# A change to a kernel

A Trainium2 kernel in Tile. Each change is traced through the code before it is run; then its result is given, and at the end why.

## The inputs

The reference program's inputs, by name, type and shape:

~~~text
x: float32 [4, 512, 512]
ctx_512: float32 [4, 512, 128]
L0_xattn_q_norm_w: float32 [512]
L0_xattn_k_norm_w: float32 [128]
L0_xattn_w_out: float32 [512, 512]
L0_ffn_W_router: float32 [512, 8]
L0_ffn_W_gate: float32 [512, 1376]
L0_ffn_W_up: float32 [512, 1376]
L0_ffn_W_down: float32 [1376, 512]
L0_ffn_sA_gate: float32 [512, 8]
L0_ffn_sB_gate: float32 [8, 1376]
L0_ffn_sA_up: float32 [512, 8]
L0_ffn_sB_up: float32 [8, 1376]
L0_ffn_sA_down: float32 [1376, 8]
L0_ffn_sB_down: float32 [8, 512]
L0_ffn_A_gate: float32 [8, 512, 8]
L0_ffn_B_gate: float32 [8, 8, 1376]
L0_ffn_A_up: float32 [8, 512, 8]
L0_ffn_B_up: float32 [8, 8, 1376]
L0_ffn_A_down: float32 [8, 1376, 8]
L0_ffn_B_down: float32 [8, 8, 512]
L0_ffn_expert_bias: float32 [8]
L1_xattn_W_k: float32 [128, 128]
L1_xattn_b_k: float32 [128]
L1_xattn_ln_gamma: float32 [512]
L1_xattn_ln_beta: float32 [512]
L1_ffn_router_w: float32 [64, 512]
L1_ffn_w_gate: float32 [64, 512, 192]
L1_ffn_w_up: float32 [64, 512, 192]
L1_ffn_w_down: float32 [64, 192, 512]
~~~

## The kernel

This version passes the check below. Parts that the changes do not touch are left out, as marked.

~~~python
import math
from contextlib import ExitStack
import concourse.bass as bass
import concourse.tile as tile
from concourse import mybir
from concourse.masks import make_causal_mask, make_identity
from concourse._compat import with_exitstack
F32 = mybir.dt.float32
F32R = mybir.dt.float32r
BF16 = mybir.dt.bfloat16
F16 = mybir.dt.float16
I32 = mybir.dt.int32
AF = mybir.ActivationFunctionType
ALU = mybir.AluOpType
AX = mybir.AxisListType
P = 128
B, T, C = 4, 512, 512
CK = 128
NT = B * T // P
TB = T // P
NC = C // P
NG, NN, HD = 4, 4, 32
NE0, RANK, DFF = 8, 8, 1376
RE = RANK * NE0 + RANK
FCH = [(f, min(P, DFF - f)) for f in range(0, DFF, P)]
NE, TOPK, F, CAP = 64, 8, 192, 128
ROWS = B * T + CAP
TINY = 2.0**-126
XE = C + NE
GROUPS = [(0, 1, 2), (3, 4, 5), (6, 7, 8), (9, 10)]
WA = 104
AHEAD, LEAST = 12, 12
RZ = P - RE
@with_exitstack
def kernel_body(ctx: ExitStack, tc: tile.TileContext, a: dict, out: bass.AP):
    nc = tc.nc
    pool = lambda name, bufs, **kw: tc.tile_pool(name=name, bufs=bufs, **kw)
    PSUM = bass.MemoryType.PSUM
    cst = ctx.enter_context(pool("cst", 1))
    sm = ctx.enter_context(pool("sm", 4))
    dram = ctx.enter_context(pool("dram", 1, space=bass.MemoryType.DRAM))
    ident = cst.tile([P, P], F32, name="ident")
    make_identity(nc, ident)
    nhalf = cst.tile([P, 8], F32, name="nhalf")
    nc.gpsimd.memset(nhalf, -0.5)
    def rpow(dst, src, eps):
        n = src.shape[1]
        e = sm.tile([P, 8], F32, tag="rpow", name="rpow")
        nc.vector.tensor_scalar(e[:, :n], src, eps, None, ALU.add)
        nc.gpsimd.tensor_tensor(dst, e[:, :n], nhalf[:, :n], ALU.pow)
    def moments(src, n=1):
        mv = sm.tile([P, n, 2], F32, tag=f"mv{n}", name="mv")
        for i, s in enumerate(src):
            st = sm.tile([P, 6], F32, tag="st", name="st")
            nc.vector.bn_stats(st, s)
            nc.vector.bn_aggr(mv[:, i, :], st)
        return mv
    def split(hi, lo, src):
        nc.scalar.copy(hi, src)
        nc.vector.tensor_tensor(lo, src, hi.bitcast(F32), ALU.subtract)
    def products(to, left, right, start, stop):
        pairs = ((0, 0), (0, 1), (1, 0))[: 2 * len(left) - 1]
        for k, (m, n) in enumerate(pairs):
            nc.tensor.matmul(to, left[m], right[n], start=start and k == 0, stop=stop and k == len(pairs) - 1)
    def spread(dst, src):
        if dst.shape[1] == 2:
            split(dst[:, 0], dst[:, 1], src)
        else:
            nc.scalar.copy(dst[:, 0], src)
    xd = [dram.tile([P, TB, C], F32, name=f"xd{b}") for b in range(B)]
    wr = ExitStack()
    wp = wr.enter_context(pool("wp", 1))
    at = ExitStack()
    ap = at.enter_context(pool("ap", 1, reuse_waits="tile"))
    pa = at.enter_context(pool("pa", 2, space=PSUM))
    PA_BUFS = {"s": 2, "st": 2, "av": 1, "den": 1, "tr": 2}
    def bank(tag):
        return pa.tile([P, 512], F32, tag=tag, name=f"ps_{tag}", bufs=PA_BUFS[tag])
    mask = ap.tile([P, 512], BF16, name="mask")
    nc.gpsimd.memset(mask[:, : 512 - P], 0.0)
    make_causal_mask(nc, mask[:, 512 - P :], mask_val=-1e30)
    identb = ap.tile([P, P], BF16, name="identb")
    nc.vector.tensor_copy(identb, ident)
    maskT = ap.tile([P, P], BF16, name="maskT")
# ... lines 85 to 88 left out
    sel = ap.tile([P, NG, HD], F32, name="sel")
# ... lines 90 to 92 left out
    rope = ap.tile([P, 2, TB, HD // 2], F32, name="rope")
    nc.sync.dma_start(rope, a["rope"].rearrange("s (i p) d -> p s i d", p=P))
    cos = ap.tile([P, TB, HD], F32, name="cos")
    sin = ap.tile([P, TB, HD], F32, name="sin")
# ... lines 97 to 100 left out
    qw = ap.tile([P, C], F32, name="qw")
    nc.gpsimd.dma_start(qw, a["L0_xattn_q_norm_w"].partition_broadcast(P))
    nc.vector.tensor_scalar(qw, qw, 1.0 / math.sqrt(HD), None, ALU.mult)
    kw = ap.tile([P, CK], F32, name="kw")
    nc.gpsimd.dma_start(kw, a["L0_xattn_k_norm_w"].partition_broadcast(P))
    def roped(dst, src, cs, sn, dims, eng):
        tmp = ap.tile([P, C], F32, tag="rtmp", name="rtmp")
        h2 = HD // 2
        s4 = src.rearrange("p (h s d) -> p h s d", s=2, d=h2)
        t4 = tmp.rearrange("p (h s d) -> p h s d", s=2, d=h2)
        for s in range(2):
            half = slice(s * h2, (s + 1) * h2)
            eng.tensor_tensor(dims(t4[:, :, s, :]), dims(s4[:, :, 1 - s, :]), sn(half), ALU.mult)
        view = lambda t: dims(t.rearrange("p (h d) -> p h d", d=HD))
        nc.vector.tensor_tensor(view(src), view(src), cs(slice(0, HD)), ALU.mult)
        nc.vector.tensor_tensor(dst, src, tmp, ALU.add)
    NH = NG * NN
    K4 = 3 * HD + 2
    state = {}
    k4s = [ap.tile([K4, NG, T], F32R, name=f"k4{i}") for i in range(2)]
    for k4 in k4s:
        nc.vector.memset(k4[3 * HD :].bitcast(F32), 1.0)
    def queries(b):
        eng = nc.gpsimd if b else nc.vector
        rows = slice(b * T, (b + 1) * T)
        x = ap.tile([P, TB, C], F32, tag="x", name="x", bufs=2)
        nc.sync.dma_start(x, a["x"][rows, :].rearrange("(i p) c -> p i c", p=P))
        ct = ap.tile([P, TB, CK], F32, tag="ct", name="ct", bufs=3)
        nc.sync.dma_start(ct, a["ctx_512"][rows, :].rearrange("(i p) c -> p i c", p=P))
        state[b] = {"ct": ct, "k4": k4s[b % 2], "qr": x}
        def keys():
            sq = ap.tile([P, TB, CK], F32, tag="sq", name="sq")
            nc.vector.tensor_tensor(sq, ct, ct, ALU.mult)
            rk = sm.tile([P, TB], F32, tag="rk", name="rk")
# ... lines 135 to 137 left out
            kn = ap.tile([P, TB, CK], F32, tag="sq", name="kn")
# ... lines 139 to 150 left out
        def keys_out():
# ... lines 152 to 155 left out
            kT = ap.tile([P, 2, T], F32R, tag="hl", name="kT", bufs=2)
            split(kT[:, 0], kT[:, 1], tr)
            side = dram.tile([NG, HD, 2, T], F32, tag="qside", name="kside", bufs=3)
# ... lines 159 to 163 left out
        def stats():
            mv = moments([x[:, i, :] for i in range(TB)], TB)
            rstd = sm.tile([P, TB], F32, tag="rstd4", name="rstd4")
            rpow(rstd, mv[:, :, 1], 1e-5)
            fac = sm.tile([P, TB], F32, tag="fac", name="fac")
            nc.vector.tensor_tensor(fac, rstd, rstd, ALU.mult)
            nc.vector.tensor_tensor(fac, fac, mv[:, :, 1], ALU.mult)
            rpow(fac, fac, 1e-5)
            nc.vector.tensor_tensor(fac, fac, rstd, ALU.mult)
            nb = sm.tile([P, TB], F32, tag="nb4", name="nb4")
            nc.vector.scalar_tensor_tensor(nb, mv[:, :, 0], -1.0, fac, ALU.mult, ALU.mult)
            state[b]["fac"], state[b]["nb"] = fac, nb
        def tile_(i):
            fac, nb = state[b]["fac"], state[b]["nb"]
            xq = x[:, i, :]
            nc.scalar.activation(xq, xq, AF.Identity, bias=nb[:, i : i + 1], scale=fac[:, i : i + 1])
            eng.tensor_tensor(xq, xq, qw, ALU.mult)
            roped(
                xq, xq,
                lambda half: cos[:, i, half].unsqueeze(1).to_broadcast([P, NH, half.stop - half.start]),
                lambda half: sin[:, i, half].unsqueeze(1).to_broadcast([P, NH, half.stop - half.start]),
                lambda t: t, eng,
            )
        return [stats, keys] + [lambda i=i: tile_(i) for i in range(TB)] + [keys_out]
    def turned_queries(b, g):
        qr = state[b]["qr"]
        tr = bank("tr")
        for i in range(TB):
            nc.tensor.transpose(tr[:, i * P : (i + 1) * P], qr[:, i, g * P : (g + 1) * P], ident)
        qT = ap.tile([P, 2, T], F32R, tag="hl", name="qT", bufs=2)
        split(qT[:, 0], qT[:, 1], tr)
        q4 = ap.tile([K4, NN, T], F32R, tag="q4", name="q4", bufs=4)
        side = dram.tile([NN, HD, 2, T], F32, tag="qside", name="qside", bufs=3)
        nc.sync.dma_start(side.rearrange("n d s t -> (n d) s t"), qT.bitcast(F32))
        for r, s in enumerate((0, 1, 0)):
            nc.sync.dma_start(q4[r * HD : (r + 1) * HD].bitcast(F32), side[:, :, s, :].rearrange("n d t -> d n t"))
        state[b, g] = {"q4": q4, "m": sm.tile([P, TB, NN], F32, tag="m", name="m"), "pt": {}, "sum": {}}
    def maxima(b, g, u):
# ... lines 202 to 213 left out
        for n, i in parts:
            w = (i + 1) * P
            junk = ap.tile([P, 512], BF16, tag="junk", name="junk", bufs=3)
# ... lines 217 to 221 left out
    def below(b, g):
        st = state[b, g]
        hl = sm.tile([P, TB, 2, NN], F32R, tag="mhl", name="mhl")
# ... lines 225 to 228 left out
        tr = bank("tr")
# ... lines 230 to 232 left out
        mT = ap.tile([2 * NN, T], F32R, tag="mT", name="mT", bufs=2)
# ... lines 234 to 239 left out
    def exponentials(b, g, u):
        st, k4 = state[b, g], state[b]["k4"]
        n = u // 5 * 2
        if u % 5 == 0:
            st["pt"][n // 2] = ap.tile([P, 2, 1280], F32, tag="pt", name="pt", bufs=4)
# ... lines 245 to 259 left out
        if u % 5 in (1, 4):
            tot = ap.tile([P, T - P], F32, tag="sum", name="sum", bufs=5)
            nc.gpsimd.tensor_tensor(tot, pt[:, n % 2, P:T], pt[:, n % 2, T : 2 * T - P], ALU.add)
            st["sum"][n] = tot
    def weighted(b, g, kc):
        st, sb = state[b, g], state[b]
        if kc == 0:
            st["av"] = bank("av")
        for n in range(NN):
            nc.tensor.matmul(
                st["av"][n * HD : (n + 1) * HD, kc * P :], sb["ct"][:, kc, g * HD : (g + 1) * HD],
                st["pt"][n // 2][:, n % 2, koff[kc] : koff[kc] + T - kc * P], start=kc == 0, stop=kc == TB - 1,
            )
        if kc == TB - 1:
            st["avs"] = ap.tile([P, T], F32, tag="avs", name="avs", bufs=4)
            nc.scalar.copy(st["avs"], st["av"])
    def summed(b, g, r):
        st, sb = state[b, g], state[b]
        if g == 0 and r == 0:
            sb["den"] = bank("den")
        lo, hi = r * P, T if r else P
        for n in range(NN):
            pt = st["pt"][n // 2][:, n % 2]
            by = st["sum"][n] if r == 1 else pt[:, koff[r] : koff[r] + hi - lo]
            nc.tensor.matmul(
                sb["den"][n * HD : (n + 1) * HD, lo:hi], sel[:, g, :], by,
                start=g == 0 and r == 0, stop=g == NG - 1 and r == TB - 1,
            )
    def inverses(b):
        sb = state[b]
        den = ap.tile([P, T], F32, tag="sq", name="dens")
        nc.scalar.copy(den, sb["den"])
        tr = bank("tr")
        for i in range(TB):
            nc.tensor.transpose(tr[:, i * P : (i + 1) * P], den[:, i * P : (i + 1) * P], ident)
        sb["inv"] = sm.tile([P, TB, NG, NN], F32, tag="inv", name="inv")
        nc.vector.reciprocal(
            sb["inv"], tr.rearrange("p (i n r) -> p i r n", i=TB, r=HD)[:, :, :NG, :]
        )
        sb["aT"] = ap.tile([P, 2, NG, T], F32R, tag="aT", name="aT")
    def scaled(b, g):
        sb = state[b]
        inv = ap.tile([P, TB, NN, HD], F32, tag="kr", name="inv")
        nc.scalar.copy(inv, sb["inv"][:, :, g, :].unsqueeze(3).to_broadcast([P, TB, NN, HD]))
        tr = bank("tr")
        for i in range(TB):
            nc.tensor.transpose(tr[:, i * P : (i + 1) * P], inv[:, i].rearrange("p n d -> p (n d)"), ident)
        avs = state[b, g]["avs"]
        nc.vector.tensor_tensor(avs, tr, avs, ALU.mult)
        split(sb["aT"][:, 0, g], sb["aT"][:, 1, g], avs)
    def output(b, i):
        aT = state[b]["aT"]
        x = ap.tile([P, C], F32, tag="xr", name="xr", bufs=2)
        nc.sync.dma_start(x, a["x"][b * T + i * P : b * T + (i + 1) * P, :])
        po = bank("tr")
        for g in range(NG):
            products(
                po, [aT[:, s, g, i * P : (i + 1) * P] for s in range(2)], [wo[:, s, g] for s in range(2)],
                g == 0, g == NG - 1,
            )
        nc.vector.tensor_tensor(x, po, x, ALU.add)
        nc.sync.dma_start(xd[b][:, i, :], x)
    A = wp.tile([P, 2, NC, WA + RE], F32R, name="A")
    bd = wp.tile([RE, 2, C], F32R, name="bd")
    def low_ranks():
        for c in range(0, NC, 2):
            raw = ap.tile([P, 2, WA + RE], F32, tag="kr", name="araw")
            nc.gpsimd.memset(raw[:, :, RE:96], 0.0)
            for lo, n, name in ((0, RE, "a_gate"), (96, NE0, "L0_ffn_W_router"), (WA, RE, "a_up")):
                nc.sync.dma_start(
                    raw[:, :, lo : lo + n], a[name][c * P : (c + 2) * P, :].rearrange("(c p) r -> p c r", p=P)
                )
            split(A[:, 0, c : c + 2], A[:, 1, c : c + 2], raw)
        raw = ap.tile([RE, C], F32, tag="kr", name="bdr")
        nc.sync.dma_start(raw, a["b_down"])
        split(bd[:, 0], bd[:, 1], raw)
    wo = ap.tile([P, 2, NG, C], F32R, name="wo")
    def out_weights(g):
        wor = ap.tile([P, C], F32, tag="xr", name="wor", bufs=2)
        nc.sync.dma_start(wor, a["w_out"][g * P : (g + 1) * P, :])
        split(wo[:, 0, g], wo[:, 1, g], wor)
    for part in queries(0):
        part()
    steps = [(b, g) for b in range(B) for g in range(NG)]
    SA = 2
    late, soon = [], []
    turned_queries(*steps[0])
    for k in range(-SA, len(steps) + 4):
# ... lines 348 to 352 left out
        if k == 0:
            low_ranks()
            for g in range(NG):
                out_weights(g)
        for u in range(10):
# ... lines 358 to 379 left out
    at.close()
    l1, l0 = ExitStack(), ExitStack()
    lc = l1.enter_context(pool("lc", 1, side="right", reuse_waits="tile"))
    odd = l1.enter_context(pool("odd", 1, side="right", reuse_waits="tile"))
    even = l0.enter_context(pool("even", 1, side="right", reuse_waits="tile"))
    lp = l0.enter_context(pool("lp", 1, side="right", reuse_waits="tile"))
    ps = ctx.enter_context(pool("ps", 2, space=PSUM, reuse_waits="tile"))
    ff = ExitStack()
    fp = ff.enter_context(pool("fp", 1, reuse_waits="tile"))
    PS_BUFS = {"gu": 3, "zd": 1, "po": 2, "l1": 2}
    def bank(tag):
        return ps.tile([P, 512], F32, tag=tag, name=f"ps_{tag}", bufs=PS_BUFS[tag])
    def transposed(dst, src, tag):
        tr = bank(tag)
        for c in range(NC):
            nc.tensor.transpose(tr[:, c * P : (c + 1) * P], src[:, c * P : (c + 1) * P], ident)
        spread(dst, tr.rearrange("p (c t) -> p c t", t=P))
    eb = fp.tile([P, NE0], F32, name="eb")
    nc.gpsimd.dma_start(eb, a["L0_ffn_expert_bias"].partition_broadcast(P))
    lower = fp.tile([P, NE0, NE0], F32, name="lower")
    nc.gpsimd.memset(lower, 0.0)
    for e in range(1, NE0):
        nc.gpsimd.memset(lower[:, e, :e], 1.0)
    wscr = [dram.tile([P, 2, 2, NC, P], F32R, name=f"wscr{j}") for j in range(len(FCH))]
    bscr = [dram.tile([P, 2, 2, P], F32R, name=f"bscr{j}") for j in range(len(FCH))]
    dscr = [dram.tile([P, 2, C + RE], F32R, name=f"dscr{j}") for j in range(len(FCH))]
    raws = {}
    def raw_tile(j):
        raws[j] = lp.tile([P, TB * XE], F32, tag="xe", name="raw") if j % 2 else lp.tile([P, 2 * NC * T], F32, tag="lT", name="raw")
    def wide(b, j):
        f, n = FCH[j]
        w = fp.tile([P, 2, 2, NC, P], F32R, tag="w", name="w", bufs=2)
        bw = fp.tile([P, 2, 2, P], F32R, tag="bw", name="bw", bufs=2)
        if b == 0:
            raw = raws[j][:, : 2 * NC * P].rearrange("p (k c f) -> p k c f", k=2, c=NC)
            for k, name in enumerate(("L0_ffn_W_gate", "L0_ffn_W_up")):
                nc.sync.dma_start(
                    raw[:, k, :, :n], a[name][:, f : f + n].rearrange("(c p) f -> p c f", p=P)
                )
            for k in range(2):
                split(w[:, 0, k, :, :n], w[:, 1, k, :, :n], raw[:, k, :, :n])
            nc.sync.dma_start(wscr[j].bitcast(F32)[:, :, :, :, :n], w.bitcast(F32)[:, :, :, :, :n])
        else:
            nc.sync.dma_start(w.bitcast(F32)[:, :, :, :, :n], wscr[j].bitcast(F32)[:, :, :, :, :n])
        bwf = bw.bitcast(F32)
        k1 = 2 * RE - RZ
        if b == 0:
            raw = fp.tile([RE, 2, P], F32, tag="braw", name="braw", bufs=2)
            for k, name in enumerate(("b_gate", "b_up")):
                nc.sync.dma_start(raw[:, k, :n], a[name][:, f : f + n])
            split(bw[:RE, :, 0, :n], bw[:RE, :, 1, :n], raw[:, :, :n])
            nc.sync.dma_start(bwf[RE:, :, 0, :n], bwf[:RZ, :, 0, :n])
            nc.sync.dma_start(bwf[RE:k1, :, 1, :n], bwf[RZ:RE, :, 0, :n])
            nc.sync.dma_start(bscr[j].bitcast(F32)[:k1, :, :, :n], bwf[:k1, :, :, :n])
            nc.sync.dma_start(bscr[j].bitcast(F32)[k1:, :, 0, :n], bwf[k1:, :, 0, :n])
        else:
            nc.sync.dma_start(bwf[:k1, :, :, :n], bscr[j].bitcast(F32)[:k1, :, :, :n])
            nc.sync.dma_start(bwf[k1:, :, 0, :n], bscr[j].bitcast(F32)[k1:, :, 0, :n])
        return w, bw
    def down(b, j):
        f, n = FCH[j]
        d = fp.tile([P, 2, C + RE], F32R, tag="d", name="d", bufs=4)
        if b == 0:
            raw = raws[j][:, 2 * NC * P : 2 * NC * P + C + RE]
            nc.sync.dma_start(raw[:n, :C], a["L0_ffn_W_down"][f : f + n, :])
            nc.sync.dma_start(raw[:n, C:], a["a_down"][f : f + n, :])
            split(d[:n, 0], d[:n, 1], raw[:n])
            nc.sync.dma_start(dscr[j].bitcast(F32)[:n], d.bitcast(F32)[:n])
        else:
            nc.sync.dma_start(d.bitcast(F32)[:n], dscr[j].bitcast(F32)[:n])
        return d
    def normed(b):
        x = (odd if b % 2 else even).tile([P, TB, C], F32, tag="x", name="x")
        nc.scalar.dma_start(x, xd[b])
        hT = fp.tile([P, 2, NC, T], F32R, tag="hT", name="hT")
        mv = moments([x[:, i, :] for i in range(TB)], TB)
        r = sm.tile([P, TB], F32, tag="rstd4", name="rstd4")
        rpow(r, mv[:, :, 1], 1e-5)
        for i in range(TB):
            h = lp.tile([P, C], F32, tag="h", name="h", bufs=4)
            nc.vector.tensor_scalar(h, x[:, i, :], mv[:, i, 0:1], r[:, i : i + 1], ALU.subtract, ALU.mult)
            transposed(hT[:, :, :, i * P : (i + 1) * P], h, "l1")
        return x, hT
    def ranks(lgT):
        lg = bank("zd")
        for i in range(TB):
            nc.tensor.transpose(
                lg[:, i * NE0 : (i + 1) * NE0], lgT[96:WA, i * P : (i + 1) * P], ident[96:WA, 96:WA]
            )
        shape = [P, TB * NE0, NE0]
        s = sm.tile([P, TB, NE0], F32, tag="s", name="s")
        nc.scalar.activation(s.rearrange("p i e -> p (i e)"), lg[:, : TB * NE0], AF.Sigmoid)
        bi = sm.tile([P, TB, NE0], F32, tag="bi", name="bi")
        nc.vector.tensor_tensor(bi, s, eb.unsqueeze(1).to_broadcast([P, TB, NE0]), ALU.add)
        gt = fp.tile(shape, F32, tag="gt", name="gt")
        eq = fp.tile(shape, F32, tag="eq", name="eq")
        for i in range(TB):
            rs = slice(i * NE0, (i + 1) * NE0)
            other = bi[:, i, :].unsqueeze(1).to_broadcast([P, NE0, NE0])
            own = bi[:, i, :].unsqueeze(2).to_broadcast([P, NE0, NE0])
            nc.vector.tensor_tensor(gt[:, rs, :], other, own, ALU.is_gt)
            nc.vector.tensor_tensor(eq[:, rs, :], other, own, ALU.is_equal)
            nc.vector.tensor_tensor(eq[:, rs, :], eq[:, rs, :], lower, ALU.mult)
        nc.vector.tensor_tensor(gt, gt, eq, ALU.add)
        w = sm.tile([P, TB, NE0], F32, tag="w", name="w")
        wf = w.rearrange("p i e -> p (i e)")
        nc.vector.tensor_reduce(wf, gt, AX.X, ALU.add)
        nc.vector.scalar_tensor_tensor(
            wf, wf, 1.5, s.rearrange("p i e -> p (i e)"), ALU.is_lt, ALU.mult
        )
        den = sm.tile([P, TB], F32, tag="den", name="den")
        nc.vector.tensor_reduce(den, w, AX.X, ALU.add)
        nc.vector.tensor_scalar(den, den, 1e-8, None, ALU.add)
        nc.vector.reciprocal(den, den)
        we = fp.tile([P, TB, RE], F32, tag="we", name="we")
        nc.gpsimd.memset(we[:, :, RE - RANK :], 1.0 / RANK)
        tr = bank("zd")
        for i in range(TB):
            nc.vector.tensor_scalar(w[:, i, :], w[:, i, :], den[:, i : i + 1], 1.0 / RANK, ALU.mult, ALU.mult)
            nc.vector.tensor_copy(
                we[:, i, : RE - RANK].rearrange("p (e r) -> p e r", r=RANK),
                w[:, i, :].unsqueeze(2).to_broadcast([P, NE0, RANK]),
            )
            nc.tensor.transpose(tr[:RE, i * P : (i + 1) * P], we[:, i, :], ident)
        wT = fp.tile([RE, T], F32, tag="wT", name="wT")
        nc.scalar.copy(wT, tr[:RE, :])
        return wT
    def feed_forward(b, x, hT):
        zs = []
        for lo, hi in ((0, WA), (WA, WA + RE)):
            z = bank("gu")
            for c in range(NC):
                products(
                    z[: hi - lo, :], [A[:, k, c, lo:hi] for k in range(2)], [hT[:, k, c, :] for k in range(2)],
                    c == 0, c == NC - 1,
                )
            zs.append(z)
        lgT = fp.tile([WA, T], F32, tag="lgT", name="lgT")
        nc.scalar.copy(lgT[96:WA, :], zs[0][96:WA, :])
        wT = ranks(lgT)
        z0 = fp.tile([P, 2, T], F32R, tag="z0", name="z0")
        z1 = fp.tile([P, 2, T], F32R, tag="z1", name="z1")
        zl = fp.tile([RE, 2, T], F32R, tag="zl", name="zl")
        for k in range(2):
            zf = fp.tile([RE, T], F32, tag="zf", name="zf")
            nc.vector.tensor_tensor(zf, zs[k][:RE, :], wT, ALU.mult)
            split(z0[:RE, k], zl[:, k], zf)
            nc.scalar.copy(z1[:RE, k], zf)
        nc.scalar.dma_start(z0.bitcast(F32)[RE:], zl.bitcast(F32)[:RZ])
        k1 = 2 * RE - RZ
        nc.scalar.dma_start(z1.bitcast(F32)[RE:k1], zl.bitcast(F32)[RZ:])
        zd = bank("zd")
        last = len(FCH) - 1
        for group in GROUPS:
            hids, ds = {}, {}
            for j in group:
# ... lines 536 to 551 left out
                sg = fp.tile([P, T], F32, tag="sg", name="sg", bufs=2)
                nc.scalar.activation(sg[:n, :], gu[0][:n, :], AF.Silu)
                nc.vector.tensor_tensor(sg[:n, :], gu[1][:n, :], sg[:n, :], ALU.mult)
                hid = fp.tile([P, 2, T], F32R, tag="hid", name="hid", bufs=4)
# ... lines 556 to 561 left out
            if last in group:
                zf = fp.tile([RE, T], F32, tag="zf", name="zf")
                nc.vector.tensor_tensor(zf, zd[:RE, :], wT, ALU.mult)
                zw = fp.tile([RE, 2, T], F32R, tag="zw", name="zw")
                split(zw[:, 0], zw[:, 1], zf)
            for i in range(TB):
                ts = slice(i * P, (i + 1) * P)
                po = bank("po")
                for j in group:
# ... lines 571 to 578 left out
    def loaded(shape, src, name):
        raw = lc.tile(shape, F32, name=name)
        nc.scalar.dma_start(raw, src)
        return raw
    def halves(raw, shape, name):
        t = lc.tile([shape[0], 2] + shape[1:], F32R, name=name)
        split(t[:, 0], t[:, 1], raw)
        return t
# ... lines 587 to 591 left out
    gam = lc.tile([P, T], F32, name="gam")
    nc.gpsimd.dma_start(gam, a["L1_xattn_ln_gamma"].partition_broadcast(P))
    nc.vector.tensor_scalar(gam, gam, -1.0, None, ALU.mult)
    bet = lc.tile([P, T], F32, name="bet")
    nc.gpsimd.dma_start(bet, a["L1_xattn_ln_beta"].partition_broadcast(P))
    nc.vector.tensor_scalar(bet, bet, -1.0, None, ALU.mult)
    def counted(shape, pattern, base, mult, name, dtype=F32):
        i = lp.tile(shape, I32, tag="cnt_i", name="cnt_i")
        nc.gpsimd.iota(i, pattern=pattern, base=base, channel_multiplier=mult)
        t = lc.tile(shape, dtype, name=name)
        nc.vector.tensor_copy(t, i)
        return t
# ... lines 604 to 608 left out
    ones = lc.tile([P, P], BF16, name="ones")
    nc.gpsimd.memset(ones, 1.0)
    upto = lc.tile([P, P], BF16, name="upto")
# ... lines 612 to 614 left out
    count = lc.tile([P, NE], BF16, name="count")
    nc.gpsimd.memset(count, 0.0)
    got = lc.tile([CAP, NE], F32, name="got")
    nc.gpsimd.memset(got, 0.0)
    table = dram.tile([ROWS, XE], F32, name="table")
    zero = lp.tile([P, TB, XE], F32, tag="xe", name="zero")
# ... lines 621 to 623 left out
    def layer1(b, x):
        alone = b == B - 1
        tag = (lambda t: t) if alone else (lambda t: "l1")
        kinds, dtype = (1, F32) if alone else (2, F32R)
# ... lines 628 to 633 left out
        cb = lp.tile([P, TB, CK], F32, tag="cb", name="cb")
        nc.scalar.dma_start(cb, a["ctx_512"][rows, :].rearrange("(i p) c -> p i c", p=P))
        tr = bank("l1")
        for i in range(TB):
            nc.tensor.transpose(tr[:, i * P : (i + 1) * P], cb[:, i, :], ident)
        cT = lp.tile([CK, kinds, T], dtype, tag="cT", name="cT")
# ... lines 640 to 642 left out
        kvf = lp.tile([CK, 1, T], F32, tag="kvf", name="kvf")
        nc.scalar.activation(kvf[:, 0], pk, AF.Identity, bias=bcol)
        kvT = kvf
        if not alone:
            kvT = lp.tile([CK, 2, T], F32R, tag="kvT", name="kvT")
            spread(kvT, kvf[:, 0])
        tr = bank("l1")
        for i in range(TB):
            nc.tensor.transpose(tr[:, i * P : (i + 1) * P], kvf[:, 0, i * P : (i + 1) * P], ident)
        kv = lp.tile([P, kinds, TB, CK], dtype, tag="kv", name="kv")
        spread(kv, tr.rearrange("p (i d) -> p i d", d=CK))
        hT = lp.tile([P, kinds, NC, T], dtype, tag="lT", name="lT")
        oT = lp.tile([CK, kinds, T], dtype, tag="cT", name="oT")
        xe = lp.tile([P, TB, XE], F32, tag="xe", name="xe")
        sims, slots = {}, {}
        def normal(ts, to):
            n = len(ts)
            mv = moments([x[:, i, :] for i in ts], n)
            r = sm.tile([P, n], F32, tag="rstd4", name="rstd4")
            rpow(r, mv[:, :, 1], 1e-5)
            if alone:
                nb = sm.tile([P, n], F32, tag="nb4", name="nb4")
                nc.vector.scalar_tensor_tensor(nb, mv[:, :, 0], -1.0, r, ALU.mult, ALU.mult)
            for k, i in enumerate(ts):
                h = to(i)
                if alone:
                    nc.scalar.activation(
                        h, x[:, i, :], AF.Identity, bias=nb[:, k : k + 1], scale=r[:, k : k + 1]
                    )
                else:
                    nc.vector.tensor_scalar(
                        h, x[:, i, :], mv[:, k, 0:1], r[:, k : k + 1], ALU.subtract, ALU.mult
                    )
                transposed(hT[:, :, :, i * P : (i + 1) * P], h, "l1")
        def rows_in(ts):
            normal(ts, lambda i: lp.tile([P, C], F32, tag="h", name="h", bufs=4))
        def valued(ts):
            po, cs = bank(tag("po")), cols(ts)
            for c in range(NC):
                products(
                    po[:, cs], of_kinds(lambda s: kv[:, s, c]), of_kinds(lambda s: hT[:, s, c, cs]),
                    c == 0, c == NC - 1,
                )
            if alone:
                nc.scalar.mul(oT[:, 0, cs], po[:, cs], C ** -0.5)
            else:
                of = lp.tile([CK, T], F32, tag="kvf", name="of")
                nc.scalar.mul(of, po, C ** -0.5)
                spread(oT, of)
        def compared(ts):
            for i in ts:
                sims[i] = bank(tag("gu"))
                products(
                    sims[i], of_kinds(lambda s: oT[:, s, i * P : (i + 1) * P]), of_kinds(lambda s: kvT[:, s]),
                    True, True,
                )
            return [sims[i] for i in ts]
        def attended(ts):
            for i in range(0, len(ts), 2):
# ... lines 702 to 704 left out
                r = sm.tile([P, n], F32, tag="rstd2", name="rstd2")
                rpow(r, mv[:, :, 1], 1e-6)
                nb = sm.tile([P, n], F32, tag="nb2", name="nb2")
                nc.vector.scalar_tensor_tensor(nb, mv[:, :, 0], -1.0, r, ALU.mult, ALU.mult)
                ss = {}
                for k, i in enumerate(two):
                    ss[i] = s = lp.tile([P, T], F32, tag="h", name="s", bufs=4)
                    nc.scalar.activation(s, sims[i], AF.Identity, bias=nb[:, k : k + 1], scale=r[:, k : k + 1])
                mx = sm.tile([P, n], F32, tag="mx", name="mx")
                tot = sm.tile([P, n], F32, tag="tot", name="tot")
# ... lines 715 to 730 left out
        def rows_out(ts):
            normal(ts, lambda i: xe[:, i, :C])
        def chosen(ts):
# ... lines 734 to 742 left out
            else:
# ... lines 744 to 749 left out
                lgT = lp.tile([NE, T], F32, tag="kvf", name="lgT")
# ... lines 751 to 753 left out
            lg = lg[:, : n * NE].rearrange("p (i e) -> p i e", e=NE)
            wide4 = lambda t: t.unsqueeze(2).to_broadcast([P, n, NE])
            mx = sm.tile([P, n], F32, tag="mx4", name="mx4")
            nc.vector.tensor_reduce(mx, lg, AX.X, ALU.max)
            pe = lp.tile([P, n, NE], F32, tag="pe", name="pe", bufs=2)
            nc.vector.tensor_tensor(pe, lg, wide4(mx), ALU.subtract)
            nc.scalar.activation(pe, pe, AF.Exp)
            tot = sm.tile([P, n], F32, tag="tot4", name="tot4")
            nc.vector.tensor_reduce(tot, pe, AX.X, ALU.add)
            nc.vector.reciprocal(tot, tot)
            nc.vector.tensor_tensor(pe, pe, wide4(tot), ALU.mult)
            nc.vector.scalar_tensor_tensor(pe, pe, TINY, pe, ALU.is_ge, ALU.mult)
            m8 = sm.tile([P, n, TOPK], F32, tag="m8", name="m8")
            rest = lp.tile([P, n, NE], F32, tag="rest", name="rest", bufs=2)
            for i in range(n):
                nc.vector.max(m8[:, i, :], pe[:, i, :])
                nc.vector.match_replace(rest[:, i, :], m8[:, i, :], pe[:, i, :], -1.0)
            ch = lp.tile([P, n, NE], BF16, tag="ch", name="ch", bufs=2)
            nc.vector.tensor_scalar(ch, rest, 0.0, None, ALU.is_lt)
            pos = bank(tag("po"))
            for i in range(n):
                p = pos[:, i * NE : (i + 1) * NE]
# ... lines 776 to 779 left out
            den = sm.tile([P, n], F32, tag="den4", name="den4")
# ... lines 781 to 784 left out
            key = lp.tile([P, n, NE], F32, tag="key", name="key")
# ... lines 786 to 789 left out
            k8 = sm.tile([P, n, TOPK], F32, tag="k8", name="k8")
            for i in range(n):
                nc.vector.max(k8[:, i, :], key[:, i, :])
            e8 = sm.tile([P, n, TOPK], F32, tag="e8", name="e8")
            nc.vector.tensor_scalar(e8, k8, 100.5, 1.0 / 256, ALU.subtract, ALU.mult)
            nc.vector.tensor_scalar(e8, e8, 1.5 * 2.0**23, 1.5 * 2.0**23, ALU.add, ALU.subtract)
            p8 = sm.tile([P, n, TOPK], F32, tag="p8", name="p8")
# ... lines 797 to 805 left out
        def placed(ts):
# ... lines 807 to 810 left out
            for k, i in enumerate(ts):
                of_expert = lp.tile([P, TOPK, NE], F16, tag="of_expert", name="of_expert", bufs=2)
                at_slot = lp.tile([P, TOPK, CAP], F16, tag="at_slot", name="at_slot", bufs=2)
                nc.vector.tensor_tensor(
                    of_expert, e8[:, k, :].unsqueeze(2).to_broadcast([P, TOPK, NE]),
                    iotae.unsqueeze(1).to_broadcast([P, TOPK, NE]), ALU.is_equal,
                )
                nc.scalar.mul(of_expert, of_expert, tok1[:, b * TB + i : b * TB + i + 1])
# ... lines 819 to 832 left out
    FH = F // 2
    def weights(e, after=None):
        g = mw.tile([P, NC, F], F32, tag="g", name="g")
        if after is not None:
            with tc.issue_after(after.ins):
                nc.gpsimd.memset(g[:1, 0, :1], 0.0)
        u = mw.tile([P, NC, F], F32, tag="u", name="u")
        d = mw.tile([FH, 2, C], F32, tag="d", name="d")
        first = nc.sync.dma_start(g, a["L1_ffn_w_gate"][e].rearrange("(p c) f -> p c f", c=NC))
        with tc.issue_after(first.ins):
            nc.sync.dma_start(u, a["L1_ffn_w_up"][e].rearrange("(p c) f -> p c f", c=NC))
            nc.sync.dma_start(d, a["L1_ffn_w_down"][e].rearrange("(c p) o -> p c o", c=2))
        return g, u, d
    xh = normed(0)
    for b in range(B):
        feed_forward(b, *xh)
        x = xh[0]
        if b + 1 < B:
            xh = normed(b + 1)
        else:
            for stack in (ff, wr, l0):
                stack.close()
            lp = l1.enter_context(pool("lp3", 1, side="right", reuse_waits="tile"))
            mw = ctx.enter_context(pool("mw", AHEAD, reuse_waits="tile"))
            ws = [weights(e) for e in range(AHEAD)]
        layer1(b, x)
    fill = sm.tile([CAP, NE], F32, tag="fill", name="fill", bufs=1)
    nc.vector.tensor_scalar(fill, got, 0.5, empty, ALU.is_lt, ALU.mult)
    idx = cst.tile([CAP, NE], I32, name="idx")
    nc.vector.scalar_tensor_tensor(idx, got, -1.0, fill, ALU.add, ALU.add)
    l1.close()
    mo = ctx.enter_context(pool("mo", 2, side="right", reuse_waits="tile"))
    def gather(e):
        xg = mo.tile([CAP, XE], F32, tag="xg", name="xg", bufs=6)
        nc.gpsimd.indirect_dma_start(
            out=xg, out_offset=None, in_=table,
            in_offset=bass.IndirectOffsetOnAxis(ap=idx[:, e : e + 1], axis=0),
        )
        return xg
    def wide_halves(gu):
        w = [mo.tile([P, 2, NC, F], F32R, tag=f"w{s}", name=f"w{s}", bufs=3) for s in range(2)]
        for k in range(2):
            split(w[0][:, k], w[1][:, k], gu[k])
        return w
    def turned(xg):
        tr = bank("l1")
        xv = xg[:, :C].rearrange("s (p c) -> s c p", c=NC)
        for c in range(NC):
            nc.tensor.transpose(tr[:, c * P : (c + 1) * P], xv[:, c, :], ident)
        xT = mo.tile([P, 2, NC, CAP], F32R, tag="xT", name="xT", bufs=3)
        split(xT[:, 0], xT[:, 1], tr.rearrange("p (c s) -> p c s", s=CAP))
        return xT
    def hidden(xT, w):
        m = bank("gu")[:, : 2 * F].rearrange("s (k f) -> s k f", f=F)
        for c in range(NC):
            products(m, [xT[:, s, c] for s in range(2)], [t[:, :, c, :] for t in w], c == 0, c == NC - 1)
        h = mo.tile([CAP, F], F32, tag="hm", name="hm", bufs=3)
        nc.scalar.activation(h, m[:, 0], AF.Silu)
        nc.vector.tensor_tensor(h, m[:, 1], h, ALU.mult)
        return h
    def turned_hidden(h):
        tr = bank("zd")
        for c in range(2):
            nc.tensor.transpose(tr[:FH, c * P : (c + 1) * P], h[:, c * FH : (c + 1) * FH], ident)
        hT = mo.tile([FH, 2, CAP], F32, tag="hmT", name="hmT", bufs=3)
        nc.scalar.copy(hT, tr[:FH, : 2 * CAP].rearrange("p (c s) -> p c s", s=CAP))
        return hT
    def result(e, xg, hT, d):
        po = bank("po")
        for c in range(2):
            nc.tensor.matmul(po, hT[:, c], d[:, c], start=c == 0, stop=c == 1)
        y = mo.tile([CAP, C], F32, tag="y", name="y", bufs=5)
        nc.scalar.mul(y, po, xg[:, C + e : C + e + 1])
        return nc.gpsimd.indirect_dma_start(
            out=out, out_offset=bass.IndirectOffsetOnAxis(ap=idx[:, e : e + 1], axis=0),
            in_=y, in_offset=None, compute_op=ALU.add,
        )
    xg, xT, w, h, hT = ({} for _ in range(5))
# ... lines 911 to 924 left out
_INS = [
# ... lines 926 to 930 left out
def kernel(**inputs):
# ... lines 932 to 942 left out
    for n in ("gate", "up", "down"):
        A, Bm = v[f"L0_ffn_A_{n}"], v[f"L0_ffn_B_{n}"]
        A = A.transpose(1, 0, 2).reshape(A.shape[1], NE0 * RANK)
# ... lines 946 to 952 left out
    for name in _INS:
        x = np.ascontiguousarray(v[name])
        arrays[f"in_{name}_dram"] = x
        args[name] = nc.dram_tensor(f"in_{name}_dram", x.shape, _mybir.dt.from_np(x.dtype), kind="ExternalInput").ap()
    o = nc.dram_tensor("out_0_dram", (ROWS, C), F32, kind="ExternalOutput").ap()
# ... lines 958 to 962 left out
~~~

## The check

Each version is built for the chip and then run in the instruction-level simulator with its race detector on. The run must end, and the outputs must be finite and agree with the reference within bounds. A version can fail by a data race, a semaphore race, a deadlock, NaN or inf, wrong values, a read of memory that it has not written, or a refusal by the build. The simulator fills memory that was never written with NaN and refuses most reads of bytes that still belong to an earlier tile. Tile gives a tile its slot at its first write; tiles of one tag take their slots in the order in which the code first writes them, while other ready work may be reordered; a deadlock over slots is found when the kernel is built.

## Change 1, to the kernel above

~~~diff
--- before.py
+++ after.py
@@ -29,7 +29,8 @@
 XE = C + NE
 GROUPS = [(0, 1, 2), (3, 4, 5), (6, 7, 8), (9, 10)]
 WA = 104
-AHEAD, LEAST = 12, 12
+AHEAD, LEAST = 12, 8
+HUGE = 3e38
 RZ = P - RE
 @with_exitstack
 def kernel_body(ctx: ExitStack, tc: tile.TileContext, a: dict, out: bass.AP):
@@ -314,7 +315,7 @@
         po = bank("tr")
         for g in range(NG):
             products(
-                po, [aT[:, s, g, i * P : (i + 1) * P] for s in range(2)], [wo[:, s, g] for s in range(2)],
+                po, [aT[:, s, g, i * P : (i + 1) * P] for s in range(2)], [wo[0][:, s, g] for s in range(2)],
                 g == 0, g == NG - 1,
             )
         nc.vector.tensor_tensor(x, po, x, ALU.add)
@@ -333,11 +334,13 @@
         raw = ap.tile([RE, C], F32, tag="kr", name="bdr")
         nc.sync.dma_start(raw, a["b_down"])
         split(bd[:, 0], bd[:, 1], raw)
-    wo = ap.tile([P, 2, NG, C], F32R, name="wo")
+    wo = []
     def out_weights(g):
+        if not wo:
+            wo.append(ap.tile([P, 2, NG, C], F32R, name="wo"))
         wor = ap.tile([P, C], F32, tag="xr", name="wor", bufs=2)
         nc.sync.dma_start(wor, a["w_out"][g * P : (g + 1) * P, :])
-        split(wo[:, 0, g], wo[:, 1, g], wor)
+        split(wo[0][:, 0, g], wo[0][:, 1, g], wor)
     for part in queries(0):
         part()
     steps = [(b, g) for b in range(B) for g in range(NG)]
@@ -350,7 +353,7 @@
             soon = queries(steps[m][0] + 1)
         if m + 1 < len(steps):
             turned_queries(*steps[m + 1])
-        if k == 0:
+        if k == 1:
             low_ranks()
             for g in range(NG):
                 out_weights(g)
@@ -381,14 +384,15 @@
     l1, l0 = ExitStack(), ExitStack()
     lc = l1.enter_context(pool("lc", 1, side="right", reuse_waits="tile"))
     odd = l1.enter_context(pool("odd", 1, side="right", reuse_waits="tile"))
+    lp = l0.enter_context(pool("lp", 1, side="right", reuse_waits="tile"))
     even = l0.enter_context(pool("even", 1, side="right", reuse_waits="tile"))
-    lp = l0.enter_context(pool("lp", 1, side="right", reuse_waits="tile"))
+    po_ = ctx.enter_context(pool("po", 2, space=PSUM, reuse_waits="tile"))
     ps = ctx.enter_context(pool("ps", 2, space=PSUM, reuse_waits="tile"))
     ff = ExitStack()
     fp = ff.enter_context(pool("fp", 1, reuse_waits="tile"))
     PS_BUFS = {"gu": 3, "zd": 1, "po": 2, "l1": 2}
     def bank(tag):
-        return ps.tile([P, 512], F32, tag=tag, name=f"ps_{tag}", bufs=PS_BUFS[tag])
+        return (po_ if tag == "po" else ps).tile([P, 512], F32, tag=tag, name=f"ps_{tag}", bufs=PS_BUFS[tag])
     def transposed(dst, src, tag):
         tr = bank(tag)
         for c in range(NC):
@@ -396,16 +400,15 @@
         spread(dst, tr.rearrange("p (c t) -> p c t", t=P))
     eb = fp.tile([P, NE0], F32, name="eb")
     nc.gpsimd.dma_start(eb, a["L0_ffn_expert_bias"].partition_broadcast(P))
-    lower = fp.tile([P, NE0, NE0], F32, name="lower")
-    nc.gpsimd.memset(lower, 0.0)
-    for e in range(1, NE0):
-        nc.gpsimd.memset(lower[:, e, :e], 1.0)
+    top = fp.tile([P, TB, TOPK], F32, name="top")
+    nc.gpsimd.memset(top, HUGE)
     wscr = [dram.tile([P, 2, 2, NC, P], F32R, name=f"wscr{j}") for j in range(len(FCH))]
     bscr = [dram.tile([P, 2, 2, P], F32R, name=f"bscr{j}") for j in range(len(FCH))]
     dscr = [dram.tile([P, 2, C + RE], F32R, name=f"dscr{j}") for j in range(len(FCH))]
     raws = {}
     def raw_tile(j):
-        raws[j] = lp.tile([P, TB * XE], F32, tag="xe", name="raw") if j % 2 else lp.tile([P, 2 * NC * T], F32, tag="lT", name="raw")
+        shape, tag = ([P, TB * XE], "xe") if j % 2 else ([P, 2 * NC * T], "hT1")
+        raws[j] = lp.tile(shape, F32, tag=tag, name="raw")
     def wide(b, j):
         f, n = FCH[j]
         w = fp.tile([P, 2, 2, NC, P], F32R, tag="w", name="w", bufs=2)
@@ -451,86 +454,76 @@
     def normed(b):
         x = (odd if b % 2 else even).tile([P, TB, C], F32, tag="x", name="x")
         nc.scalar.dma_start(x, xd[b])
-        hT = fp.tile([P, 2, NC, T], F32R, tag="hT", name="hT")
+        hT = lp.tile([P, 2, NC, T], F32R, tag=f"hT{b % 2}", name="hT")
         mv = moments([x[:, i, :] for i in range(TB)], TB)
         r = sm.tile([P, TB], F32, tag="rstd4", name="rstd4")
         rpow(r, mv[:, :, 1], 1e-5)
         for i in range(TB):
-            h = lp.tile([P, C], F32, tag="h", name="h", bufs=4)
+            h = lp.tile([P, C], F32, tag="h", name="h", bufs=3)
             nc.vector.tensor_scalar(h, x[:, i, :], mv[:, i, 0:1], r[:, i : i + 1], ALU.subtract, ALU.mult)
             transposed(hT[:, :, :, i * P : (i + 1) * P], h, "l1")
-        return x, hT
+        zc = fp.tile([WA, 2, T], F32, tag="zc", name="zc")
+        for k, (lo, hi) in enumerate(((0, WA), (WA, WA + RE))):
+            z = bank("gu")
+            for c in range(NC):
+                products(
+                    z[: hi - lo, :], [A[:, s, c, lo:hi] for s in range(2)], [hT[:, s, c, :] for s in range(2)],
+                    c == 0, c == NC - 1,
+                )
+            nc.scalar.copy(zc[: hi - lo, k], z[: hi - lo, :])
+        wT = ranks(zc[96:, 0])
+        z0 = fp.tile([P, 2, T], F32R, tag="z0", name="z0", bufs=2)
+        z1 = fp.tile([P, 2, T], F32R, tag="z1", name="z1", bufs=2)
+        zl = fp.tile([RE, 2, T], F32R, tag="zl", name="zl")
+        for k in range(2):
+            nc.vector.tensor_tensor(zc[:RE, k], zc[:RE, k], wT, ALU.mult)
+            split(z0[:RE, k], zl[:, k], zc[:RE, k])
+            nc.scalar.copy(z1[:RE, k], zc[:RE, k])
+        nc.scalar.dma_start(z0.bitcast(F32)[RE:], zl.bitcast(F32)[:RZ])
+        nc.scalar.dma_start(z1.bitcast(F32)[RE : 2 * RE - RZ], zl.bitcast(F32)[RZ:])
+        return x, hT, z0, z1, wT
     def ranks(lgT):
-        lg = bank("zd")
+        lg = bank("l1")
         for i in range(TB):
             nc.tensor.transpose(
-                lg[:, i * NE0 : (i + 1) * NE0], lgT[96:WA, i * P : (i + 1) * P], ident[96:WA, 96:WA]
-            )
-        shape = [P, TB * NE0, NE0]
+                lg[:, i * NE0 : (i + 1) * NE0], lgT[:, i * P : (i + 1) * P], ident[96:WA, 96:WA]
+            )
         s = sm.tile([P, TB, NE0], F32, tag="s", name="s")
         nc.scalar.activation(s.rearrange("p i e -> p (i e)"), lg[:, : TB * NE0], AF.Sigmoid)
         bi = sm.tile([P, TB, NE0], F32, tag="bi", name="bi")
         nc.vector.tensor_tensor(bi, s, eb.unsqueeze(1).to_broadcast([P, TB, NE0]), ALU.add)
-        gt = fp.tile(shape, F32, tag="gt", name="gt")
-        eq = fp.tile(shape, F32, tag="eq", name="eq")
-        for i in range(TB):
-            rs = slice(i * NE0, (i + 1) * NE0)
-            other = bi[:, i, :].unsqueeze(1).to_broadcast([P, NE0, NE0])
-            own = bi[:, i, :].unsqueeze(2).to_broadcast([P, NE0, NE0])
-            nc.vector.tensor_tensor(gt[:, rs, :], other, own, ALU.is_gt)
-            nc.vector.tensor_tensor(eq[:, rs, :], other, own, ALU.is_equal)
-            nc.vector.tensor_tensor(eq[:, rs, :], eq[:, rs, :], lower, ALU.mult)
-        nc.vector.tensor_tensor(gt, gt, eq, ALU.add)
+        m8 = sm.tile([P, TB, TOPK], F32, tag="m8", name="m8")
+        for i in range(TB):
+            nc.vector.max(m8[:, i, :], bi[:, i, :])
+        nc.vector.tensor_copy(top[:, :, :2], m8[:, :, :2])
+        for i in range(TB):
+            nc.vector.match_replace(bi[:, i, :], top[:, i, :], bi[:, i, :], HUGE)
         w = sm.tile([P, TB, NE0], F32, tag="w", name="w")
-        wf = w.rearrange("p i e -> p (i e)")
-        nc.vector.tensor_reduce(wf, gt, AX.X, ALU.add)
-        nc.vector.scalar_tensor_tensor(
-            wf, wf, 1.5, s.rearrange("p i e -> p (i e)"), ALU.is_lt, ALU.mult
-        )
+        nc.vector.scalar_tensor_tensor(w, bi, HUGE, s, ALU.is_ge, ALU.mult)
         den = sm.tile([P, TB], F32, tag="den", name="den")
         nc.vector.tensor_reduce(den, w, AX.X, ALU.add)
-        nc.vector.tensor_scalar(den, den, 1e-8, None, ALU.add)
+        nc.vector.tensor_scalar(den, den, 1e-8, RANK, ALU.add, ALU.mult)
         nc.vector.reciprocal(den, den)
         we = fp.tile([P, TB, RE], F32, tag="we", name="we")
         nc.gpsimd.memset(we[:, :, RE - RANK :], 1.0 / RANK)
-        tr = bank("zd")
-        for i in range(TB):
-            nc.vector.tensor_scalar(w[:, i, :], w[:, i, :], den[:, i : i + 1], 1.0 / RANK, ALU.mult, ALU.mult)
-            nc.vector.tensor_copy(
-                we[:, i, : RE - RANK].rearrange("p (e r) -> p e r", r=RANK),
-                w[:, i, :].unsqueeze(2).to_broadcast([P, NE0, RANK]),
-            )
+        shape = [P, TB, NE0, RANK]
+        nc.vector.tensor_tensor(
+            we[:, :, : RE - RANK].rearrange("p i (e r) -> p i e r", r=RANK), w.unsqueeze(3).to_broadcast(shape),
+            den.unsqueeze(2).unsqueeze(3).to_broadcast(shape), ALU.mult,
+        )
+        tr = bank("l1")
+        for i in range(TB):
             nc.tensor.transpose(tr[:RE, i * P : (i + 1) * P], we[:, i, :], ident)
-        wT = fp.tile([RE, T], F32, tag="wT", name="wT")
+        wT = fp.tile([RE, T], F32, tag="wT", name="wT", bufs=2)
         nc.scalar.copy(wT, tr[:RE, :])
         return wT
-    def feed_forward(b, x, hT):
-        zs = []
-        for lo, hi in ((0, WA), (WA, WA + RE)):
-            z = bank("gu")
-            for c in range(NC):
-                products(
-                    z[: hi - lo, :], [A[:, k, c, lo:hi] for k in range(2)], [hT[:, k, c, :] for k in range(2)],
-                    c == 0, c == NC - 1,
-                )
-            zs.append(z)
-        lgT = fp.tile([WA, T], F32, tag="lgT", name="lgT")
-        nc.scalar.copy(lgT[96:WA, :], zs[0][96:WA, :])
-        wT = ranks(lgT)
-        z0 = fp.tile([P, 2, T], F32R, tag="z0", name="z0")
-        z1 = fp.tile([P, 2, T], F32R, tag="z1", name="z1")
-        zl = fp.tile([RE, 2, T], F32R, tag="zl", name="zl")
-        for k in range(2):
-            zf = fp.tile([RE, T], F32, tag="zf", name="zf")
-            nc.vector.tensor_tensor(zf, zs[k][:RE, :], wT, ALU.mult)
-            split(z0[:RE, k], zl[:, k], zf)
-            nc.scalar.copy(z1[:RE, k], zf)
-        nc.scalar.dma_start(z0.bitcast(F32)[RE:], zl.bitcast(F32)[:RZ])
+    def feed_forward(b, x, hT, z0, z1, wT, between):
         k1 = 2 * RE - RZ
-        nc.scalar.dma_start(z1.bitcast(F32)[RE:k1], zl.bitcast(F32)[RZ:])
         zd = bank("zd")
         last = len(FCH) - 1
         for group in GROUPS:
+            if last in group:
+                between()
             hids, ds = {}, {}
             for j in group:
                 n = FCH[j][1]
@@ -562,7 +555,7 @@
             if last in group:
                 zf = fp.tile([RE, T], F32, tag="zf", name="zf")
                 nc.vector.tensor_tensor(zf, zd[:RE, :], wT, ALU.mult)
-                zw = fp.tile([RE, 2, T], F32R, tag="zw", name="zw")
+                zw = fp.tile([RE, 2, T], F32R, tag="zl", name="zw")
                 split(zw[:, 0], zw[:, 1], zf)
             for i in range(TB):
                 ts = slice(i * P, (i + 1) * P)
@@ -651,7 +644,7 @@
             nc.tensor.transpose(tr[:, i * P : (i + 1) * P], kvf[:, 0, i * P : (i + 1) * P], ident)
         kv = lp.tile([P, kinds, TB, CK], dtype, tag="kv", name="kv")
         spread(kv, tr.rearrange("p (i d) -> p i d", d=CK))
-        hT = lp.tile([P, kinds, NC, T], dtype, tag="lT", name="lT")
+        hT = lp.tile([P, kinds, NC, T], dtype, tag=f"hT{b % 2}", name="lT")
         oT = lp.tile([CK, kinds, T], dtype, tag="cT", name="oT")
         xe = lp.tile([P, TB, XE], F32, tag="xe", name="xe")
         sims, slots = {}, {}
@@ -675,7 +668,7 @@
                     )
                 transposed(hT[:, :, :, i * P : (i + 1) * P], h, "l1")
         def rows_in(ts):
-            normal(ts, lambda i: lp.tile([P, C], F32, tag="h", name="h", bufs=4))
+            normal(ts, lambda i: lp.tile([P, C], F32, tag="h", name="h", bufs=3))
         def valued(ts):
             po, cs = bank(tag("po")), cols(ts)
             for c in range(NC):
@@ -708,7 +701,7 @@
                 nc.vector.scalar_tensor_tensor(nb, mv[:, :, 0], -1.0, r, ALU.mult, ALU.mult)
                 ss = {}
                 for k, i in enumerate(two):
-                    ss[i] = s = lp.tile([P, T], F32, tag="h", name="s", bufs=4)
+                    ss[i] = s = lp.tile([P, T], F32, tag="h", name="s", bufs=3)
                     nc.scalar.activation(s, sims[i], AF.Identity, bias=nb[:, k : k + 1], scale=r[:, k : k + 1])
                 mx = sm.tile([P, n], F32, tag="mx", name="mx")
                 tot = sm.tile([P, n], F32, tag="tot", name="tot")
@@ -755,7 +748,7 @@
             wide4 = lambda t: t.unsqueeze(2).to_broadcast([P, n, NE])
             mx = sm.tile([P, n], F32, tag="mx4", name="mx4")
             nc.vector.tensor_reduce(mx, lg, AX.X, ALU.max)
-            pe = lp.tile([P, n, NE], F32, tag="pe", name="pe", bufs=2)
+            pe = lp.tile([P, n, NE], F32, tag="pe", name="pe", bufs=1 + alone)
             nc.vector.tensor_tensor(pe, lg, wide4(mx), ALU.subtract)
             nc.scalar.activation(pe, pe, AF.Exp)
             tot = sm.tile([P, n], F32, tag="tot4", name="tot4")
@@ -764,11 +757,11 @@
             nc.vector.tensor_tensor(pe, pe, wide4(tot), ALU.mult)
             nc.vector.scalar_tensor_tensor(pe, pe, TINY, pe, ALU.is_ge, ALU.mult)
             m8 = sm.tile([P, n, TOPK], F32, tag="m8", name="m8")
-            rest = lp.tile([P, n, NE], F32, tag="rest", name="rest", bufs=2)
+            rest = lp.tile([P, n, NE], F32, tag="rest", name="rest", bufs=1 + alone)
             for i in range(n):
                 nc.vector.max(m8[:, i, :], pe[:, i, :])
                 nc.vector.match_replace(rest[:, i, :], m8[:, i, :], pe[:, i, :], -1.0)
-            ch = lp.tile([P, n, NE], BF16, tag="ch", name="ch", bufs=2)
+            ch = lp.tile([P, n, NE], BF16, tag="ch", name="ch", bufs=1 + alone)
             nc.vector.tensor_scalar(ch, rest, 0.0, None, ALU.is_lt)
             pos = bank(tag("po"))
             for i in range(n):
@@ -810,7 +803,7 @@
             put = slots["put"]
             for k, i in enumerate(ts):
                 of_expert = lp.tile([P, TOPK, NE], F16, tag="of_expert", name="of_expert", bufs=2)
-                at_slot = lp.tile([P, TOPK, CAP], F16, tag="at_slot", name="at_slot", bufs=2)
+                at_slot = lp.tile([P, TOPK, CAP], F16, tag="at_slot", name="at_slot", bufs=1 + alone)
                 nc.vector.tensor_tensor(
                     of_expert, e8[:, k, :].unsqueeze(2).to_broadcast([P, TOPK, NE]),
                     iotae.unsqueeze(1).to_broadcast([P, TOPK, NE]), ALU.is_equal,
@@ -843,13 +836,14 @@
             nc.sync.dma_start(u, a["L1_ffn_w_up"][e].rearrange("(p c) f -> p c f", c=NC))
             nc.sync.dma_start(d, a["L1_ffn_w_down"][e].rearrange("(c p) o -> p c o", c=2))
         return g, u, d
-    xh = normed(0)
+    started = {0: normed(0)}
+    def start(b):
+        if b < B:
+            started[b] = normed(b)
     for b in range(B):
-        feed_forward(b, *xh)
-        x = xh[0]
-        if b + 1 < B:
-            xh = normed(b + 1)
-        else:
+        x = started[b][0]
+        feed_forward(b, *started[b], lambda: start(b + 1))
+        if b + 1 == B:
             for stack in (ff, wr, l0):
                 stack.close()
             lp = l1.enter_context(pool("lp3", 1, side="right", reuse_waits="tile"))
~~~

### Trace

1. Hunks in order.
- `LEAST` 12 to 8, new `HUGE`. The printed lines show no use of `LEAST`.
- `wo` becomes a list filled at the first `out_weights`; `output` reads `wo[0]`.
- `low_ranks` and `out_weights` move from `k == 0` to `k == 1`; tags "kr", "xr".
- `lp` is opened before `even`; a separate PSUM pool takes tag "po".
- `lower` goes; `top` [P, 4, 8] filled with `HUGE` comes.
- `raw_tile`: even j moves from tag "lT" to tag "hT1" in `lp`.
- `normed`: `hT` moves from `fp` to `lp` tag `hT{b % 2}`; the low-rank products, `ranks`, `z0`, `z1`, `zl` and `wT` are now made here.
- `ranks`: banks "zd" become "l1"; comparison tables are replaced by `max` and `match_replace`.
- `feed_forward` takes the finished tiles and calls `between()` before the last group; `zw` shares tag "zl".
- `layer1`: "lT" becomes `hT{b % 2}`; "h" goes to 3 slots; "pe", "rest", "ch" and "at_slot" go to `1 + alone`.
- The driver starts `normed(b + 1)` inside `feed_forward(b)`.

2. `wo`: does any `output` run before `wo[0]` exists? The callers lie in the omitted part of the step loop. `output` needs `aT`, which `scaled` fills from `avs` and from `inverses`, and `inverses` needs `den` complete over all four g. With one (b, g) per step that would fall after k = 1, but the scheduling lines are left out, so this stays without a verdict.

3. PSUM banks: tags give gu 3, zd 1, l1 2 in `ps` and po 2 in `po_`, 8 banks in all. The Trainium skill's PSUM page gives 8 banks of 2 KiB per partition, and a [P, 512] F32 tile is 2048 bytes. It fits exactly, as before. Are the banks of `normed(b + 1)` free while `zd` is open in `feed_forward(b)`? `ranks` now uses `bank("l1")`, so it never asks for the single "zd" bank held by the down accumulation. Each `z = bank("gu")` is emptied by `nc.scalar.copy(zc[...], z[...])` right away. That suspicion closes.

4. `ranks` values. `bi` is [P, 4, 8]; `max` gives 8 sorted values, and the first two are copied into `top[:, :, :2]`. The other six stay at `HUGE`. Does the filler match something? Before replacement no `bi` is near 3e38; after it, a match would replace `HUGE` by `HUGE`. `is_ge HUGE` then selects the two winners and multiplies by `s`. `den = (sum + 1e-8) * 8`, then the reciprocal, so the weight is w / (8 (sum + 1e-8)): the same 1/RANK factor as before. Column counts: 64 expert columns, and 8 set by the memset to 1/8, total RE = 72. Values close.

5. `zc` writes and reads. Trip k = 0 writes rows 0:104 of `zc[:, 0]`; trip k = 1 writes rows 0:72 of `zc[:, 1]`. `ranks(zc[96:, 0])` reads 8 rows starting at 96, all written. The transpose takes `ident[96:WA, 96:WA]`, with the same start partition. The multiplications read `zc[:RE, k]`, all written. `z0[RE:]` gets 56 rows from `zl[:56]`, and `z1[72:88]` gets 16 rows from `zl[56:72]`, as before. No unwritten read appears here.

6. Tag "zl", one slot: `zl` of `normed(b + 1)` is first written before `zw` of `feed_forward(b)`. Its last readers are the two scalar DMAs inside that same `normed`. `zw` can follow them. `z0`, `z1` and `wT` have two slots each, for b and b + 1. Closed.

7. `x` pools: `normed(b + 1)` writes the other parity from b. The former user is block b - 1, whose `layer1(b - 1)` precedes `feed_forward(b)` in the code. For b = 3, `start(4)` does nothing, so nothing in `lp` remains wanted after `l0.close()`. Closing `l0` leaves `even` first, then `lp`: the reverse of the entry order.

8. Tag "hT1", one slot since pool `lp` has bufs 1. Who takes it, in order, while b = 0? `FCH` has ceil(1376 / 128) = 11 entries, j = 0..10. Even j (0, 2, 4, 6, 8, 10) go to "hT1", odd j to "xe". Sizes agree: 2·4·512 F32 is 16384 bytes, like `hT`.
 First trips: group (0, 1, 2) writes raw 0, which `wide` and `down` read by `split`; then raw 2 takes the slot. `normed(0)` holds "hT0", so nothing conflicts.
 Middle trip: group (6, 7, 8) writes raw 6, then raw 8, each released after its splits.
 Last group (9, 10): `if last in group: between()` runs before `for j in group`. It calls `start(1)`, so `normed(1)`, whose `hT` has tag "hT1" and is first written by `transposed`. Then the loop reaches j = 10, and raw 10 also wants "hT1".

9. Is `hT` of block 1 finished when `normed(1)` ends? It is returned in `x, hT, z0, z1, wT` and passed to `feed_forward(1, ...)`. The gate and up products there stand partly in left-out lines, but `wide` loads `w` as [P, 2, 2, NC, P], the full-width weights over NC chunks of C. The only matching moving operand among the arguments is `hT`; the products printed in `normed` use only `A`. So `hT` of block 1 is read in `feed_forward(1)`, through every j.

10. Could raw 10 be written before `between()`? A slot is taken at the first write, which is the DMA `nc.sync.dma_start(raw[:, k, :, :n], ...)` in `wide(0, 10)`, not at `raw_tile(10)`. The call to `wide` is in the left-out part. With `for j in group` directly after `between()`, and `w` at two slots, the natural place is inside that loop. A prefetch of two across the group edge would be needed to escape: j = 8, 9 and 10 would each want a `w`. That is not excluded line by line, but is unlikely.

11. Follow the wait. Raw 10 waits for the release of block 1's `hT`. That release waits for the products of `feed_forward(1)`. Those need `w` of wide(1, 0), tag "w", whose first write comes after that of `w` for (0, 10) in code order. `w(0, 10)` is written by `split(w..., raw...)`, which reads raw 10. Also, `wscr[10]` is written from it and read back by `wide(1, 10)`. So raw 10 waits on block 1, and block 1 waits on raw 10. It is a cycle, not a delay.

12. Do blocks 1 to 3 repeat it? No: raws exist only under `if b == 0`. `layer1(b)` takes `hT{b % 2}` after `feed_forward(b)` has read the same parity, and `normed(b + 1)` has the other parity. The only crossing is j = 10 at b = 0.

13. Space: `z0`, `z1`, `wT` and `zc` grow; `lower`, `gt`, `eq`, `lgT`, `zw` and one "h" slot go; the `hT` move is neutral, since "lT" goes. The total cannot be formed from the printed lines. "h" at 3 slots holds two `s` tiles per pair; the rest of `attended` is left out.

14. Weighing: the cycle on "hT1" is met while the slots are assigned, before any value is computed, and it is independent of the schedule if `wide(0, 10)` stands in its loop. A space refusal is possible but unsupported. The forecast is that the build finds a deadlock over the "hT1" slot between block 1's `hT` and raw 10.

Verdict before the run: it deadlocks (chance of passing: 12 in 100).

### Result

The version deadlocked.

~~~text
DeadlockException: Deadlock detected!
Tile x_6071 (needed by I-6072, InstDMACopy from kernel.py::456) is waiting for a slot of tag 'x' (without tag= or offset=, a tile's tag is its name) of pool 'even' (bufs=1); all of that tag's slots are held by x_4015.
Tile x_7249 (needed by I-7250, InstDMACopy from kernel.py::456) is waiting for a slot of tag 'x' (without tag= or offset=, a tile's tag is its name) of pool 'odd' (bufs=1); all of that tag's slots are held by x_4857.
Tile raw_5054 (needed by I-5057, InstDMACopy from kernel.py::419) is waiting for a slot of tag 'hT1' of pool 'lp' (bufs=1); all of that tag's slots are held by hT_4859.
Tile we_7359 (needed by I-7360, InstMemset from kernel.py::508) is waiting for a slot of tag 'we' (without tag= or offset=, a tile's tag is its name) of pool 'fp' (bufs=1); all of that tag's slots are held by we_6181.
Tile bw_5572 (needed by I-5574, InstDMACopy from kernel.py::439) is waiting for a slot of tag 'bw' (without tag= or offset=, a tile's tag is its name) of pool 'fp' (bufs=2); all of that tag's slots are held by bw_5056, bw_5526.
Tile cb_7523 (needed by I-7524, InstDMACopy from kernel.py::628) is waiting for a slot of tag 'cb' (without tag= or offset=, a tile's tag is its name) of pool 'lp' (bufs=1); all of that tag's slots are held by cb_6345.
Tile ps_po_5145 (needed by I-5146, InstMatmult from kernel.py::65) is waiting for a slot of tag 'po' of pool 'po' (bufs=2); all of that tag's slots are held by ps_po_5123, ps_po_5134.
If the tiles on a line above must be live at the same time, raise bufs= for their tag or give some of them another tag.
  line 952, in kernel: with _tile.TileContext(nc, schedule_with_timeline_sim=True) as tc:
~~~

## Trying a fix

Steps 8 to 11 found it: `raw_5054` is raw 10 and `hT_4859` is block 1's `hT`, on the one "hT1" slot of 'lp'. Raw 10 needs a slot free of block 1; "xe" serves, since `layer1(0)` takes it only afterwards, and `between()` stays put.

~~~diff
--- before.py
+++ after.py
@@ -408,5 +408,5 @@
     raws = {}
     def raw_tile(j):
-        shape, tag = ([P, TB * XE], "xe") if j % 2 else ([P, 2 * NC * T], "hT1")
+        shape, tag = ([P, TB * XE], "xe") if j % 2 or j == len(FCH) - 1 else ([P, 2 * NC * T], "hT1")
         raws[j] = lp.tile(shape, F32, tag=tag, name="raw")
     def wide(b, j):
~~~

Raw 10 now follows raw 9 on "xe" and needs 1024 + 584 = 1608 elements of the 2304 there, so no space is added. Raw 9 is released by the splits of `wide` and `down`; if left-out lines delay `down(0, 9)`, the wait is likely still short of a cycle. What remains is a fault hidden by the deadlock, such as the `HUGE` comparison or the step order around `wo`; that weighs moderately. Chance of passing: 80 in 100.

The patched version passed the check.

The run confirms that the wait on "hT1" is gone and that the values agree; the patched version was not run on a chip. The patch cures the fault and leaves `between()` in place. It gives up loading raw 10 while raw 9 is still being split. The calls of `raw_tile` and `wide` are left out, so that `raw_5054` is raw 10 is read from its number and from the patch, which moves raw 10 alone and passes. Moving `between()` behind the loop over `group` was another place, untried.

## Why change 1 failed

The rule is the one under "The check": tiles of one tag get their slots in the code order of their first writes. A tile moved ahead of an older block's last user of its tag closes a cycle if that user can get no slot but the moved tile's and the moved tile's last reader depends on that user.

Before the change the even raws had `"lT"`, a tag that no `normed` takes, and `normed(b + 1)` ran after `feed_forward(b)`.

On a chip. The build stops while the instructions are being ordered, so no program exists and nothing reaches a chip.

The trace in hindsight. The forecast was right, and by the real cause. Steps 8 to 11 decided it: eleven chunks, only j = 10 taking `hT1` after `between()`, and the return path through `w` and `wscr[10]`. Recounted: 3 + 1 + 2 + 2 = 8 banks; 4096 floats = 16384 bytes; 56 and 16 rows from `zl`.

Step 10 guessed the place of the `wide` call, which is left out; `raw_5054` numbered after `hT_4859` supports it. Step 9 inferred the readers of `hT` from left-out products. Step 2 rested on an unseen loop and step 13 could form no sum. The patched version keeps those parts of change 1 and passes the simulator's check as a whole; no run tested them alone.

To carry over. When work for the next block is moved ahead of the current block's end, list every tag that the moved code writes, with its number of slots, and check that no later tile of the current block has to wait for a slot that the moved tile frees only after a reader which itself depends on that later tile.
